# A change to a kernel

A Trainium2 kernel in raw Bass. Each change is traced through the code before it is run; then its result is given, and at the end why.

## The inputs

The reference program's inputs, by name, type and shape:

~~~text
x: float32 [128, 32, 512]
itok_B_78_3631: int32 [128]
itok_B_0_15: int32 [128]
itok_B_2_6: int32 [128]
L0_cond_log_dt: float32 [32]
L0_cond_C: float32 [32, 64, 2]
L0_cond_log_A_real: float32 [32, 64]
L0_cond_A_imag: float32 [32, 64]
L0_cond_D: float32 [32]
L1_cond_weights: float32 [16, 32, 32]
L2_cond_weights: float32 [16, 32, 32]
L3_cond_W_gate: float32 [1376, 512]
L3_cond_W_up: float32 [1376, 512]
L3_cond_W_down: float32 [512, 1376]
L3_cond_A_gate: float32 [1, 16, 16, 512]
L3_cond_B_gate: float32 [1, 16, 1376, 16]
L3_cond_A_up: float32 [1, 16, 16, 512]
L3_cond_B_up: float32 [1, 16, 1376, 16]
L3_cond_A_down: float32 [1, 16, 16, 1376]
L3_cond_B_down: float32 [1, 16, 512, 16]
~~~

## The kernel

This version passes the check below.

~~~python
import math
from contextlib import ExitStack
import concourse.bass as bass
from concourse import mybir
ALU = mybir.AluOpType
ACT = mybir.ActivationFunctionType
F32 = mybir.dt.float32
F32R = mybir.dt.float32r
I32 = mybir.dt.int32
SP, ACTE = mybir.EngineType.SP, mybir.EngineType.Activation
B, C, T = 128, 32, 512
NS = 64
NCOND = 16
F = 1376
NA, RANK = 16, 16
P = 128
KT = T // P
FT = -(-F // P)
FTAIL = F - (FT - 1) * P
FP = FT * P
UI, UN = 32, T // 32
GB = P // C
NG = 2
BB = NG * GB
TB = BB * C
NBLK = B // BB
WGU = 2 * KT * FP
WCOLS = WGU + FT * T
NWC = 8
WC = WCOLS // NWC
NW0 = 1
NWP = 4
BJ = 2
BCH = [list(range(j, min(j + BJ, FT))) for j in range(0, FT, BJ)]
WA, WAD, WB, WBD = RANK * 2 * KT, RANK * FT, FT * 2 * P, T
XJ = (4, 7)
WBDJ = {1: (0, 1), 2: (2, 3), 3: (4, 5), 4: (6, 7)}
AGJ = {6: (0, 1, 2), 7: (3, 4, 5), 8: (6, 7)}
AGSJ = 9
BDJ = 5
CHJ = {2 * c - 1: c for c in range(2, len(BCH))}
MIXJ = (6, 9)
RESJ = 1
ROUND = 12582912.0
PIC = 3.1415925
C1 = 6.28125
C2 = 2.0 * math.pi - C1
L1 = 0.693359375
L2 = math.log(2.0) - L1
K_ID, K_BLK = 0, 128
K_N = 384
K_T, K_PU, K_PV, K_S = 0, 512, 528, 560
K_PN = 568
UCOLS, VCOLS = C * UN, C * UI
X_SB = UCOLS
X_SBH = UCOLS + C
X_COS = UCOLS + 2 * C
X_CB = X_COS + UCOLS
X_V = X_CB + C
X_N = X_V + VCOLS
def cond_resid_kernel(nc, xT, x, lens, idx, ssm, dskip, cst, cstp, w1t, w2, wall, ta, tad, tb, tbd, out):
    kpad = nc.dram_tensor("kpad", (C, P + T), F32, kind="Internal").ap()
    x1p = nc.dram_tensor("x1p", (B * C, T), F32, kind="Internal").ap()
    tm_d = nc.dram_tensor("tm_d", (NCOND, C, 2, C), F32, kind="Internal").ap()
    x1p_bct = x1p.rearrange("(b c) t -> b c t", c=C)
    ctx = ExitStack()
    with ctx:
        def sem(name):
            return ctx.enter_context(nc.semaphore(name))
        def sbin(stack):
            return lambda name, shape, dt=F32: stack.enter_context(nc.sbuf_tensor(name, shape, dt))
        ps = ctx.enter_context(nc.psum_tensor("ps", [P, 8, 512], F32))
        acc = [ps[:, g, :] for g in range(NG)]
        x3p = [ps[:, 2 + g, :] for g in range(NG)]
        wk = [ps[:, 4 + n, :] for n in range(2)]
        la = ps[:, 6, :]
        tdp = ps[:, 7, 0:TB]
        yp = [ps[:, n, :] for n in range(4)]
        kp = [ps[0:UN, 6 + n, :] for n in range(2)]
        wmp = ps[0:C, 5, :]
        def split_buffers(name, shape):
            hi = sbin(ctx)(name + "_hi", shape, F32R)
            with ExitStack() as raw_only:
                raw = sbin(raw_only)(name + "_raw", shape)
            return hi, raw, sbin(ctx)(name + "_lo", shape, F32R)
        sb = sbin(ctx)
        cs = sb("cs", [P, K_N])
        ixs = sb("ixs", [1, 2 * B], I32)
        leni = sb("leni", [P, 1], I32)
        lenf = sb("lenf", [P, 1])
        w_hi, w_raw, w_lo = split_buffers("w", [P, WCOLS])
        wres = [w_hi[:], w_lo[:]]
        conv = ExitStack()
        prep = ExitStack()
        sb = sbin(prep)
        csp = sb("csp", [P, K_PN])
        pk = sb("pk", [P, 5, C])
        dsk = sb("dsk", [1, C])
        xs = sb("xs", [P, X_N])
        kk = sb("kk", [P, X_N])
        ex = sb("ex", [P, UCOLS + VCOLS])
        sm = sb("sm", [P, 24, C])
        two_k = sb("two_k", [P, 2, C], I32)
        zer = sb("zer", [C, P])
        kf = sb("kf", [UN, C, UI])
        wms = sb("wms", [C, NCOND, 2, C])
        w1s = sb("w1s", [C, NCOND, C])
        w2s = sb("w2s", [C, NCOND, C])
        prep.close()
        sb = sbin(conv)
        us = [sb("us_hi", [P, 4, KT * B], F32R), sb("us_lo", [P, 4, KT * B], F32R)]
        ts_ = [sb("ts_hi", [P, 4, T], F32R), sb("ts_lo", [P, 4, T], F32R)]
        yo = sb("yo", [P, 4, T])
        tr = sb("tr", [P, 4, T])
        ur = sb("ur", [P, 4, KT * B])
        mk = sb("mk", [P, T])
        conv.close()
        sb = sbin(ctx)
        adg_hi, adg_raw, adg_lo = split_buffers("adg", [P, BB * WAD])
        bg_hi, bg_raw, bg_lo = split_buffers("bg", [P, 2, BJ * 2 * P])
        bdg_hi, bdg_raw, bdg_lo = split_buffers("bdg", [P, WBD])
        x1s = [sb("x1_hi", [P, T], F32R), sb("x1_lo", [P, T], F32R)]
        x3n = sb("x3n", [P, NG, T])
        xres = sb("xres", [P, NG, T])
        x3s = [sb("x3_hi", [P, KT, TB], F32R), sb("x3_lo", [P, KT, TB], F32R)]
        tsb = sb("tsb", [P, 2, TB])
        th = [sb("t_hi", [P, 2, TB], F32R), sb("t_lo", [P, 2, TB], F32R)]
        sg = sb("sg", [P, 2, TB])
        ac = [sb("act_hi", [P, 2, TB], F32R), sb("act_lo", [P, 2, TB], F32R)]
        tdm = sb("tdm", [P, TB])
        tdt = [sb("tdt_hi", [P, TB], F32R), sb("tdt_lo", [P, TB], F32R)]
        ag_hi, ag_raw, ag_lo = split_buffers("ag", [P, BB * WA])
        io = sb("io", [P, 2, T])
        wbd = sb("wbd", [P, NG, 2, P], F32R)
        names = """pk cst cstp small lens w12 zer kf kst kout wm wms tst u0 u1 tt0 tt1
            a1 da dch ph ex tg kuv kps uhi thi usp0 usp1 usp2 usp3 tsp0 tsp1 tsp2 tsp3 whi wlo wlv y0 y1 y2 y3
            ev0 ev1 ev2 ev3 yst0 yst1 done ag aghi aglo adg adhi adlo b0 b1 bhi blo bdg bdhi bdlo wbd
            xin xr xsum x1hi x1lo x3mm x3n x3t res x3hi x3lo la tm th tl gu silu mul ahi alo down
            tdone tdm tdth tdtl accd evac ost wz""".split() + [f"wl{n}" for n in range(NWC)]
        s = {n: sem("s_" + n) for n in names}
        def at(eng, value):
            return value if isinstance(value, int) else eng.snap(value)
        wgu = [w[:, 0:WGU].rearrange("p (u k f) -> p u k f", u=2, k=KT) for w in wres]
        wdn = [w[:, WGU:WCOLS].rearrange("p (j t) -> p j t", j=FT) for w in wres]
        ident = cs[:, K_ID:K_ID + P]
        blk = cs[:, K_BLK:K_BLK + TB]
        tvals = csp[:, K_T:K_T + T]
        def load_toeplitz(eng, h, p):
            src = kpad[bass.ds(h, 2), 0:T] if not isinstance(h, int) else kpad[h:h + 2, 0:T]
            src = bass.AP(src.tensor, src.offset, [[1, P], [P + T, 2], [1, T]])
            eng.dma_start(tr[:, 2 * p:2 * p + 2, :], src).then_inc(s[f"tt{p}"], 16)
        def rows_of(b):
            return b // GB, (b % GB) * C, (b % GB + 1) * C
        def entries(engine, i, which, count):
            row = ixs[0:1, bass.ds((i * 2 + which) * BB, BB)]
            _, values = nc.values_load_multi_w_load_instructions(row, engines=(engine,), min_val=0, max_val=count - 1)
            return [bass.ds(v, 1) for v in values]
        def load_ag(eng, e, batches):
            for b in batches:
                eng.dma_start(ag_raw[:, b * WA:(b + 1) * WA], ta[e[b]].rearrange("a p w -> (a p) w")
                              ).then_inc(s["ag"], 16)
        def load_wbd(eng, e, batches):
            for b in batches:
                g, p0, p1 = rows_of(b)
                eng.dma_start(wbd[p0:p1, g, :, p0:p1].bitcast(F32), tm_d[e[b]].rearrange("a c l d -> (a c) l d")
                              ).then_inc(s["wbd"], 16)
        pu = csp[:, K_PU:K_PU + UN]
        pv = csp[:, K_PV:K_PV + UI]
        def outer(eng, dst, col, powers, n):
            return eng.tensor_tensor(dst.rearrange("p (h n) -> p h n", n=n),
                                     sm[:, col, :].unsqueeze(2).to_broadcast([P, C, n]),
                                     powers.unsqueeze(1).to_broadcast([P, C, n]), ALU.mult)
        def w_cols(n):
            return slice(n * WC, (n + 1) * WC)
        block = ctx.enter_context(nc.Block())
        @block.sync
        def _(sp):
            sp.dma_start(pk[:], ssm).then_inc(s["pk"], 16)
            sp.dma_start(csp[:], cstp).then_inc(s["cstp"], 16)
            sp.dma_start(cs[:], cst).then_inc(s["cst"], 16)
            sp.dma_start(w1s[:], w1t).then_inc(s["w12"], 16)
            sp.dma_start(w2s[:], w2).then_inc(s["w12"], 16)
            sp.dma_start(dsk[:], dskip).then_inc(s["small"], 16)
            sp.dma_start(leni[:], lens).then_inc(s["lens"], 16)
            sp.dma_start(ixs[:], idx).then_inc(s["small"], 16)
            for p in range(2):
                sp.dma_start(ur[:, 2 * p:2 * p + 2, :], xT[2 * p:2 * p + 2].rearrange("c p w -> p c w")
                             ).then_inc(s[f"u{p}"], 16)
            for n in range(NWC - 1):
                sp.dma_start(w_raw[:, w_cols(n)], wall[:, w_cols(n)]).then_inc(s[f"wl{n}"], 16)
            sp.wait_ge(s["wms"], 2)
            sp.dma_start(tm_d.rearrange("s c l d -> c s l d"), wms[:]).then_inc(s["tst"], 16)
            sp.wait_ge(s["small"], 32)
            first_mixes, first_adapters = entries(SP, 0, 1, NCOND), entries(SP, 0, 0, NA)
            sp.wait_ge(s["wz"], 1)
            sp.wait_ge(s["tst"], 16)
            load_wbd(sp, first_mixes, range(BB))
            def conv_io(it, first, last):
                nxt = [at(sp, it * 4 + 4 + 2 * p) for p in range(2)]
                here = [at(sp, it * 4 + 2 * p) for p in range(2)]
                def load_u(p):
                    sp.wait_ge(s[f"usp{2 * p}"], it + 1)
                    sp.wait_ge(s[f"usp{2 * p + 1}"], it + 1)
                    sp.dma_start(ur[:, 2 * p:2 * p + 2, :],
                                 xT[bass.ds(nxt[p], 2)].rearrange("c p w -> p c w")).then_inc(s[f"u{p}"], 16)
                if first:
                    load_u(0)
                    load_u(1)
                    load_ag(sp, first_adapters, range(BB))
                    sp.dma_start(io[:, 1, :], x[0:P, :]).then_inc(s["xin"], 16)
                for p in range(2):
                    if not last:
                        if not first:
                            load_u(p)
                        sp.wait_ge(s[f"tsp{2 * p}"], it + 1)
                        sp.wait_ge(s[f"tsp{2 * p + 1}"], it + 1)
                        load_toeplitz(sp, nxt[p], p)
                    sp.wait_ge(s[f"ev{2 * p}"], it + 1)
                    sp.wait_ge(s[f"ev{2 * p + 1}"], it + 1)
                    sp.dma_start(x1p_bct[:, bass.ds(here[p], 2), :], yo[:, 2 * p:2 * p + 2, :]
                                 ).then_inc(s[f"yst{p}"], 16)
            conv_io(0, True, False)
            with sp.Fori(1, C // 4 - 1) as it:
                conv_io(it, False, False)
            conv_io(C // 4 - 1, False, True)
            sp.wait_ge(s["yst0"], 16 * C // 4)
            sp.wait_ge(s["yst1"], 16 * C // 4)
            sp.dma_start(io[:, 0, :], x1p[0:P, :]).then_inc(s["xin"], 16)
            sp.wait_ge(s["done"], 3)
            def load_adg(e, free):
                if free is not None:
                    sp.wait_ge(*free)
                for b in range(BB):
                    sp.dma_start(adg_raw[:, b * WAD:(b + 1) * WAD], tad[e[b]].rearrange("a p w -> (a p) w")
                                 ).then_inc(s["adg"], 16)
            def load_b(e, c, free):
                if free is not None:
                    sp.wait_ge(*free)
                o, w = BCH[c][0] * 2 * P, len(BCH[c]) * 2 * P
                for b in range(BB):
                    sp.dma_start(bg_raw[b * RANK:(b + 1) * RANK, c % 2, 0:w],
                                 tb[e[b], :, o:o + w].rearrange("a k w -> (a k) w")).then_inc(s[f"b{c % 2}"], 16)
            def load_bdg(e, free):
                if free is not None:
                    sp.wait_ge(*free)
                for b in range(BB):
                    sp.dma_start(bdg_raw[b * RANK:(b + 1) * RANK, :], tbd[e[b]].rearrange("a k w -> (a k) w")
                                 ).then_inc(s["bdg"], 16)
            def load_x(i, g, stored=None):
                first = at(sp, i * TB + g * P)
                if stored is not None:
                    sp.wait_ge(s["ost"], stored)
                if g > 0:
                    sp.wait_ge(s["x1lo"], i * NG + g)
                sp.dma_start(io[:, 0, :], x1p[bass.ds(first, P), :]).then_inc(s["xin"], 16)
                sp.dma_start(io[:, 1, :], x[bass.ds(first, P), :]).then_inc(s["xin"], 16)
            def store_out(i):
                first = [at(sp, i * TB + g * P) for g in range(NG)]
                for g in range(NG):
                    sp.wait_ge(s["evac"], (i + 1) * NG + g + 1)
                    sp.dma_start(out[bass.ds(first[g], P), :], io[:, g, :]).then_inc(s["ost"], 16)
            def block_io(i, first, last):
                e = entries(SP, i, 0, NA)
                if first:
                    sp.dma_start(xres[:, 0, :], x1p[P:2 * P, :]).then_inc(s["xr"], 16)
                    sp.dma_start(xres[:, 1, :], x[P:2 * P, :]).then_inc(s["xr"], 16)
                load_b(e, 0, None if first else (s["gu"], (i - 1) * FT + BCH[-2][-1] + 1))
                load_b(e, 1, None if first else (s["gu"], i * FT))
                load_adg(e, None if first else (s["tdone"], i))
                load_bdg(e, None if first else (s["accd"], i))
                if not first:
                    store_out(i - 1)
                for c in range(2, len(BCH)):
                    load_b(e, c, (s["gu"], i * FT + BCH[c - 2][-1] + 1))
                    if c < 4 and not last:
                        load_x(i + 1, c - 2, i * 16 * NG if c == 2 and not first else None)
            block_io(0, True, False)
            with sp.Fori(1, NBLK - 1) as i:
                block_io(i, False, False)
            block_io(NBLK - 1, False, True)
            store_out(NBLK - 1)
            sp.wait_ge(s["ost"], 16 * NG * NBLK)
        @block.gpsimd
        def _(pool):
            nc.gpsimd.memset(zer[:], 0.0).then_inc(s["zer"], 1)
            nc.gpsimd.memset(wbd[:].bitcast(F32), 0.0).then_inc(s["wz"], 1)
            pool.wait_ge(s["da"], 1)
            pool.wait_ge(s["cstp"], 16)
            outer(nc.gpsimd, ex[:, 0:UCOLS], 2, pu, UN)
            outer(nc.gpsimd, ex[:, UCOLS:], 2, pv, UI).then_inc(s["ex"], 1)
            pool.wait_ge(s["w12"], 32)
            pool.wait_ge(s["cst"], 16)
            idc = cs[0:C, K_ID:K_ID + C].unsqueeze(1).to_broadcast([C, NCOND, C])
            nc.gpsimd.tensor_tensor(w1s[:], w1s[:], idc, ALU.add).then_inc(s["kst"], 1)
            nc.gpsimd.tensor_tensor(w2s[:], w2s[:], idc, ALU.add).then_inc(s["kst"], 1)
            def w_low(n):
                pool.wait_ge(s["whi"], n + 1)
                nc.gpsimd.tensor_tensor(w_lo[:, w_cols(n)], w_raw[:, w_cols(n)], w_hi[:, w_cols(n)].bitcast(F32),
                                        ALU.subtract).then_inc(s["wlo"], 1)
            w_low(0)
            pool.wait_ge(s["tg"], 1)
            nc.gpsimd.tensor_tensor(xs[:, X_V:X_N], xs[:, X_V:X_N], ex[:, UCOLS:], ALU.mult).then_inc(s["kuv"], 1)
            for n in range(1, NWP):
                w_low(n)
            def lows(it):
                for k in range(4):
                    pool.wait_ge(s["thi"], it * 4 + k + 1)
                    nc.gpsimd.tensor_tensor(ts_[1][:, k, :], tr[:, k, :], ts_[0][:, k, :].bitcast(F32),
                                            ALU.subtract).then_inc(s[f"tsp{k}"], 1)
            with pool.Fori(0, C // 4) as it:
                lows(it)
            for k in range(4):
                pool.wait_ge(s[f"tsp{k}"], C // 4)
            pool.wait_ge(s["yst0"], 16 * C // 4)
            pool.wait_ge(s["yst1"], 16 * C // 4)
            pool.sem_inc(s["done"], 1)
            pool.wait_ge(s["done"], 3)
            def block_sum(i, g):
                pool.wait_ge(s["xin"], (i * NG + g) * 32)
                nc.gpsimd.tensor_tensor(io[:, 0, :], io[:, 0, :], io[:, 1, :], ALU.add).then_inc(s["xsum"], 1)
                pool.wait_ge(s["x1hi"], i * NG + g + 1)
                nc.gpsimd.tensor_tensor(x1s[1][:], io[:, 0, :], x1s[0][:].bitcast(F32),
                                        ALU.subtract).then_inc(s["x1lo"], 1)
            def ag_low(i):
                pool.wait_ge(s["aghi"], i + 1)
                nc.gpsimd.tensor_tensor(ag_lo[:], ag_raw[:], ag_hi[:].bitcast(F32), ALU.subtract
                                        ).then_inc(s["aglo"], 1)
            def bdg_low(i):
                pool.wait_ge(s["bdhi"], i + 1)
                nc.gpsimd.tensor_tensor(bdg_lo[:], bdg_raw[:], bdg_hi[:].bitcast(F32), ALU.subtract
                                        ).then_inc(s["bdlo"], 1)
            ag_low(0)
            for n in range(NWP + 2, NWC):
                w_low(n)
            def lows3(i, last):
                for j in range(FT):
                    m = P if j < FT - 1 else FTAIL
                    pool.wait_ge(s["ahi"], i * FT + j + 1)
                    nc.gpsimd.tensor_tensor(ac[1][0:m, j % 2, :], sg[0:m, j % 2, :], ac[0][0:m, j % 2, :].bitcast(F32),
                                            ALU.subtract).then_inc(s["alo"], 1)
                    if j in XJ and not last:
                        block_sum(i + 1, XJ.index(j))
                    if j == BDJ:
                        bdg_low(i)
                    if j == AGSJ and not last:
                        ag_low(i + 1)
            with pool.Fori(0, NBLK - 1) as i:
                lows3(i, False)
            lows3(NBLK - 1, True)
        @block.scalar
        def _(act):
            def w_high(chunks):
                for n in chunks:
                    act.wait_ge(s[f"wl{n}"], 16)
                    nc.scalar.activation(w_hi[:, w_cols(n)], w_raw[:, w_cols(n)], ACT.Copy).then_inc(s["whi"], 1)
            act.wait_ge(s["zer"], 1)
            act.dma_start(kpad[:, 0:P - 1], zer[:, 0:P - 1]).then_inc(s["kout"], 16)
            act.wait_ge(s["ex"], 1)
            nc.scalar.activation(sm[:, 4, :], sm[:, 2, :], ACT.Tanh, scale=0.5).then_inc(s["a1"], 1)
            nc.scalar.activation(ex[:], ex[:], ACT.Exp).then_inc(s["a1"], 1)
            w_high(range(0, NW0))
            act.wait_ge(s["ph"], 1)
            for lo, hi, off in ((0, X_COS, None), (X_COS, X_V, K_S + 4), (X_V, X_N, K_S + 3)):
                last = nc.scalar.activation(xs[:, lo:hi], xs[:, lo:hi], ACT.Sin,
                                            **({} if off is None else {"bias": csp[:, off:off + 1]}))
            last.then_inc(s["tg"], 1)
            act.wait_ge(s["wm"], 1)
            wm3 = wmp.rearrange("c (s d) -> c s d", d=C)
            nc.scalar.activation(wms[:, :, 0, :].bitcast(F32R), wm3, ACT.Copy).then_inc(s["wms"], 1)
            w_high(range(NW0, NWC - 1))
            act.wait_ge(s["kf"], 1)
            act.dma_start(kpad[:, P - 1:P - 1 + T].rearrange("h (i j) -> i h j", j=UI), kf[:]).then_inc(s["kout"], 16)
            for k in range(4):
                act.wait_ge(s[f"u{k // 2}"], 16)
                nc.scalar.activation(us[0][:, k, :], ur[:, k, :], ACT.Copy).then_inc(s["uhi"], 1)
            act.wait_ge(s["kout"], 32)
            act.wait_ge(s["tst"], 16)
            for p in range(2):
                load_toeplitz(act, 2 * p, p)
            act.dma_start(w_raw[:, w_cols(NWC - 1)], wall[:, w_cols(NWC - 1)]).then_inc(s[f"wl{NWC - 1}"], 16)
            def highs(it, first):
                for k in range(4):
                    if not first:
                        act.wait_ge(s[f"u{k // 2}"], it * 16 + 16)
                        act.wait_ge(s[f"y{k}"], it)
                        nc.scalar.activation(us[0][:, k, :], ur[:, k, :], ACT.Copy).then_inc(s["uhi"], 1)
                    act.wait_ge(s[f"tt{k // 2}"], it * 16 + 16)
                    nc.scalar.activation(ts_[0][:, k, :], tr[:, k, :], ACT.Copy).then_inc(s["thi"], 1)
            highs(0, True)
            w_high((NWC - 1,))
            with act.Fori(1, C // 4) as it:
                highs(it, False)
            for k in range(4):
                act.wait_ge(s[f"y{k}"], C // 4)
            act.sem_inc(s["done"], 1)
            act.wait_ge(s["done"], 3)
            def x1_hi(i, g, first=False, xin=io):
                act.wait_ge(s["xsum"], i * NG + g + 1)
                if not first:
                    act.wait_ge(s["x3mm"], i * NG + g)
                nc.scalar.activation(x1s[0][:], xin[:, 0, :], ACT.Copy).then_inc(s["x1hi"], 1)
            def x3_copy(i, g, first=False):
                act.wait_ge(s["x3mm"], i * NG + g + 1)
                if not first:
                    act.wait_ge(s["res"], i)
                nc.scalar.activation(x3n[:, g, :], x3p[g], ACT.Copy).then_inc(s["x3n"], 1)
            def residual(i):
                act.wait_ge(s["evac"], (i + 1) * NG)
                nc.scalar.activation(xres[:], x3n[:], ACT.Copy).then_inc(s["res"], 1)
            def ag_hi_(i):
                act.wait_ge(s["ag"], (i + 1) * 16 * BB)
                nc.scalar.activation(ag_hi[:], ag_raw[:], ACT.Copy).then_inc(s["aghi"], 1)
            def adg_hi_(i):
                act.wait_ge(s["adg"], (i + 1) * 16 * BB)
                nc.scalar.activation(adg_hi[:], adg_raw[:], ACT.Copy).then_inc(s["adhi"], 1)
            def bdg_hi_(i):
                act.wait_ge(s["bdg"], (i + 1) * 16 * BB)
                nc.scalar.activation(bdg_hi[:], bdg_raw[:], ACT.Copy).then_inc(s["bdhi"], 1)
            def b_hi(i, c):
                w = len(BCH[c]) * 2 * P
                act.wait_ge(s[f"b{c % 2}"], (i * (len(BCH) // 2) + c // 2 + 1) * 16 * BB)
                nc.scalar.activation(bg_hi[:, c % 2, 0:w], bg_raw[:, c % 2, 0:w], ACT.Copy).then_inc(s["bhi"], 1)
            def x3_hi(i):
                for g in range(NG):
                    act.wait_ge(s["x3t"], i * NG + g + 1)
                    nc.scalar.activation(x3s[0][:, :, g * P:(g + 1) * P],
                                         x3p[g].rearrange("p (k n) -> p k n", k=KT), ACT.Copy).then_inc(s["x3hi"], 1)
            def t_hi(i):
                act.wait_ge(s["tm"], i + 1)
                nc.scalar.activation(th[0][:], tsb[:], ACT.Copy).then_inc(s["th"], 1)
            def act_tile(i, j):
                m = P if j < FT - 1 else FTAIL
                act.wait_ge(s["gu"], i * FT + j + 1)
                nc.scalar.activation(sg[0:m, j % 2, :], wk[j % 2][0:m, 0:TB], ACT.Silu).then_inc(s["silu"], 1)
                act.wait_ge(s["mul"], i * FT + j + 1)
                nc.scalar.activation(ac[0][0:m, j % 2, :], sg[0:m, j % 2, :], ACT.Copy).then_inc(s["ahi"], 1)
            ag_hi_(0)
            x1_hi(0, 0, True)
            x3_copy(0, 0, True)
            x1_hi(0, 1, xin=xres)
            x3_copy(0, 1, True)
            x3_hi(0)
            b_hi(0, 0)
            t_hi(0)
            act_tile(0, 0)
            b_hi(0, 1)
            adg_hi_(0)
            def act_block(i, last):
                for j in range(1, FT):
                    act_tile(i, j)
                    if j in CHJ:
                        b_hi(i, CHJ[j])
                    if j == RESJ:
                        residual(i)
                    if j == BDJ:
                        bdg_hi_(i)
                    if last:
                        continue
                    if j == 1:
                        conds = entries(ACTE, i + 1, 1, NCOND)
                    if j == 4:
                        adapters = entries(ACTE, i + 1, 0, NA)
                    if j in WBDJ:
                        load_wbd(act, conds, WBDJ[j])
                    if j in AGJ:
                        load_ag(act, adapters, AGJ[j])
                    if j in XJ:
                        x1_hi(i + 1, XJ.index(j))
                    if j in MIXJ:
                        x3_copy(i + 1, MIXJ.index(j))
                    if j == AGSJ:
                        ag_hi_(i + 1)
                if not last:
                    x3_hi(i + 1)
                    b_hi(i + 1, 0)
                    t_hi(i + 1)
                act.wait_ge(s["tdm"], i + 1)
                nc.scalar.activation(tdt[0][:], tdm[:], ACT.Copy).then_inc(s["tdth"], 1)
                if not last:
                    act_tile(i + 1, 0)
                    b_hi(i + 1, 1)
                if not last:
                    adg_hi_(i + 1)
            with act.Fori(0, NBLK - 1) as i:
                act_block(i, False)
            act_block(NBLK - 1, True)
        @block.vector
        def _(dve):
            chain = [0]
            def link(ins):
                chain[0] += 1
                ins.then_inc(s["dch"], 1)
                dve.wait_ge(s["dch"], chain[0])
            V = nc.vector
            def w_low(n):
                dve.wait_ge(s["whi"], n + 1)
                V.tensor_tensor(w_lo[:, w_cols(n)], w_raw[:, w_cols(n)], w_hi[:, w_cols(n)].bitcast(F32),
                                ALU.subtract).then_inc(s["wlv"], 1)
            def v(n):
                return sm[:, n, :]
            DT, EA, A_, BI, TH = 0, 1, 2, 3, 4
            aim, cr, ci = pk[:, 2, :], pk[:, 3, :], pk[:, 4, :]
            dve.wait_ge(s["pk"], 16)
            ek, er, eq, e0 = sm[:, 5:7, :], sm[:, 7:9, :], sm[:, 9:11, :], sm[:, 11:13, :]
            link(V.tensor_scalar(e0, pk[:, 0:2, :], 87.0, -87.0, ALU.min, ALU.max))
            link(V.tensor_scalar(ek, e0, 1.0 / math.log(2.0), ROUND, ALU.mult, ALU.add))
            link(V.tensor_scalar(ek, ek, -ROUND, None, ALU.add))
            link(V.scalar_tensor_tensor(out=er, in0=ek, scalar=-L1, in1=e0, op0=ALU.mult, op1=ALU.add))
            V.tensor_scalar(two_k[:], ek, 127.0, 2.0 ** 23, ALU.add, ALU.mult)
            link(V.scalar_tensor_tensor(out=er, in0=ek, scalar=-L2, in1=er, op0=ALU.mult, op1=ALU.add))
            link(V.tensor_scalar(eq, er, 1.0 / 5040.0, None, ALU.mult))
            for n in range(6, 0, -1):
                link(V.scalar_tensor_tensor(out=eq, in0=eq, scalar=1.0 / math.factorial(n), in1=er, op0=ALU.add,
                                            op1=ALU.mult))
            link(V.scalar_tensor_tensor(out=sm[:, 0:2, :], in0=eq, scalar=1.0, in1=two_k[:].bitcast(F32),
                                        op0=ALU.add, op1=ALU.mult))
            V.scalar_tensor_tensor(out=v(A_), in0=v(EA), scalar=-1.0, in1=v(DT), op0=ALU.mult, op1=ALU.mult
                                   ).then_inc(s["da"], 1)
            link(V.tensor_tensor(v(BI), aim, v(DT), ALU.mult))
            dve.wait_ge(s["cstp"], 16)
            outer(V, xs[:, 0:UCOLS], BI, pu, UN)
            outer(V, xs[:, X_COS:X_COS + UCOLS], BI, pu, UN)
            outer(V, xs[:, X_V:X_N], BI, pv, UI)
            V.tensor_copy(xs[:, X_SB:X_SB + C], v(BI))
            V.tensor_copy(xs[:, X_CB:X_CB + C], v(BI))
            link(V.tensor_scalar(xs[:, X_SBH:X_SBH + C], v(BI), 0.5, None, ALU.mult))
            i2p = 1.0 / (2.0 * math.pi)
            col = [csp[:, K_S + n:K_S + n + 1] for n in range(8)]
            parts = ((0, X_COS, 0.0, PIC, -PIC), (X_COS, X_V, 0.25, PIC - math.pi / 2, -PIC - math.pi / 2),
                     (X_V, X_N, col[2], col[5], col[6]))
            for lo, hi, turn, _, _ in parts:
                last = V.tensor_scalar(kk[:, lo:hi], xs[:, lo:hi], i2p, turn, ALU.mult, ALU.add)
            link(last)
            link(V.tensor_scalar(kk[:], kk[:], ROUND, -ROUND, ALU.add, ALU.add))
            for c in (C1, C2):
                link(V.scalar_tensor_tensor(out=xs[:], in0=kk[:], scalar=-c, in1=xs[:], op0=ALU.mult, op1=ALU.add))
            for lo, hi, _, top, bottom in parts:
                last = V.tensor_scalar(xs[:, lo:hi], xs[:, lo:hi], top, bottom, ALU.min, ALU.max)
            last.then_inc(s["ph"], 1)
            dve.wait_ge(s["lens"], 16)
            link(V.tensor_copy(lenf[:], leni[:]))
            link(V.tensor_scalar(mk[:], tvals, lenf[:, 0:1], None, ALU.is_lt))
            dve.wait_ge(s["a1"], 2)
            OM, RC, EM, A2, I2, ER, EI, GR, GI, TR_, TI = 5, 6, 7, 8, 9, 10, 11, 12, 13, 14, 15
            T1, T2, PP, QQ, XA, XB = 16, 17, 18, 19, 20, 22
            def pair(n):
                return sm[:, n:n + 2, :]
            def twice(a):
                return a.unsqueeze(1).to_broadcast([P, 2, C])
            V.tensor_tensor(v(A2), v(EA), v(EA), ALU.mult)
            V.tensor_tensor(v(T1), aim, aim, ALU.mult)
            link(V.tensor_scalar(v(OM), v(TH), -1.0, 1.0, ALU.mult, ALU.add))
            V.tensor_tensor(v(A2), v(A2), v(T1), ALU.add)
            link(V.reciprocal(v(RC), v(OM)))
            V.reciprocal(v(I2), v(A2))
            link(V.scalar_tensor_tensor(out=v(EM), in0=v(TH), scalar=2.0, in1=v(RC), op0=ALU.mult, op1=ALU.mult))
            dve.wait_ge(s["tg"], 1)
            sb_, cb, sbh = xs[:, X_SB:X_SB + C], xs[:, X_CB:X_CB + C], xs[:, X_SBH:X_SBH + C]
            V.tensor_tensor(v(T1), sbh, sbh, ALU.mult)
            V.scalar_tensor_tensor(out=v(EI), in0=v(EM), scalar=1.0, in1=sb_, op0=ALU.add, op1=ALU.mult)
            link(V.tensor_tensor(v(ER), v(EM), cb, ALU.mult))
            link(V.scalar_tensor_tensor(out=v(ER), in0=v(T1), scalar=-2.0, in1=v(ER), op0=ALU.mult, op1=ALU.add))
            V.tensor_tensor(pair(XA), pair(ER), twice(aim), ALU.mult)
            link(V.tensor_tensor(pair(XB), pair(ER), twice(v(EA)), ALU.mult))
            V.tensor_tensor(v(GR), v(XA + 1), v(XB), ALU.subtract)
            link(V.scalar_tensor_tensor(out=v(GI), in0=v(XB + 1), scalar=-1.0, in1=v(XA), op0=ALU.mult,
                                        op1=ALU.subtract))
            link(V.tensor_tensor(pair(GR), pair(GR), twice(v(I2)), ALU.mult))
            V.tensor_tensor(pair(XA), pair(GR), twice(cr), ALU.mult)
            link(V.tensor_tensor(pair(XB), pair(GR), twice(ci), ALU.mult))
            V.tensor_tensor(v(TR_), v(XA), v(XB + 1), ALU.subtract)
            link(V.tensor_tensor(v(TI), v(XA + 1), v(XB), ALU.add))
            sre, sim = csp[:, K_S:K_S + 1], csp[:, K_S + 1:K_S + 2]
            V.tensor_scalar(v(T1), v(TI), sim, None, ALU.mult)
            link(V.tensor_scalar(v(T2), v(TR_), sim, None, ALU.mult))
            V.scalar_tensor_tensor(out=v(PP), in0=v(TR_), scalar=sre, in1=v(T1), op0=ALU.mult, op1=ALU.subtract)
            link(V.scalar_tensor_tensor(out=v(QQ), in0=v(TI), scalar=sre, in1=v(T2), op0=ALU.mult, op1=ALU.add))
            us3 = kk[:, 0:UCOLS].rearrange("p (h n) -> p h n", n=UN)
            uc3 = kk[:, UCOLS:2 * UCOLS].rearrange("p (h n) -> p h n", n=UN)
            V.tensor_tensor(us3, xs[:, 0:UCOLS].rearrange("p (h n) -> p h n", n=UN),
                            v(QQ).unsqueeze(2).to_broadcast([P, C, UN]), ALU.mult)
            link(V.tensor_tensor(uc3, xs[:, X_COS:X_COS + UCOLS].rearrange("p (h n) -> p h n", n=UN),
                                 v(PP).unsqueeze(2).to_broadcast([P, C, UN]), ALU.mult))
            link(V.tensor_tensor(kk[:, 0:UCOLS], kk[:, UCOLS:2 * UCOLS], kk[:, 0:UCOLS], ALU.subtract))
            V.tensor_tensor(kk[:, 0:UCOLS], kk[:, 0:UCOLS], ex[:, 0:UCOLS], ALU.mult).then_inc(s["kuv"], 1)
            dve.wait_ge(s["wms"], 1)
            V.tensor_tensor(wms[:, :, 1, :].bitcast(F32R), wmp.rearrange("c (s d) -> c s d", d=C),
                            wms[:, :, 0, :], ALU.subtract).then_inc(s["wms"], 1)
            for n in range(2):
                dve.wait_ge(s["kps"], n + 1)
                last = V.tensor_scalar(kf[:].rearrange("i h j -> i (h j)")[:, n * 512:(n + 1) * 512], kp[n], 2.0,
                                       None, ALU.mult)
            link(last)
            dve.wait_ge(s["small"], 32)
            d0 = kf[0:1, :, 0:1].rearrange("i h j -> i (h j)")
            V.tensor_tensor(d0, d0, dsk[:], ALU.add).then_inc(s["kf"], 1)
            w_low(NWP)
            def evac(it, first):
                def u_low(k):
                    dve.wait_ge(s["uhi"], it * 4 + k + 1)
                    V.tensor_tensor(us[1][:, k, :], ur[:, k, :], us[0][:, k, :].bitcast(F32),
                                    ALU.subtract).then_inc(s[f"usp{k}"], 1)
                def out_of_psum(k):
                    dve.wait_ge(s[f"y{k}"], it + 1)
                    if not first:
                        dve.wait_ge(s[f"yst{k // 2}"], it * 16)
                    V.tensor_tensor(yo[:, k, :], yp[k], mk[:], ALU.mult).then_inc(s[f"ev{k}"], 1)
                if first:
                    for k in range(4):
                        u_low(k)
                    w_low(NWP + 1)
                    out_of_psum(0)
                else:
                    u_low(0)
                    u_low(1)
                    u_low(2)
                    out_of_psum(0)
                    u_low(3)
                out_of_psum(1)
                out_of_psum(2)
                out_of_psum(3)
            evac(0, True)
            with dve.Fori(1, C // 4) as it:
                evac(it, False)
            dve.wait_ge(s["ev3"], C // 4)
            for k in range(4):
                dve.wait_ge(s[f"usp{k}"], C // 4)
            dve.sem_inc(s["done"], 1)
            dve.wait_ge(s["done"], 3)
            dve.sem_inc(s["evac"], NG)
            def x3_lo(i):
                for g in range(NG):
                    dve.wait_ge(s["x3hi"], i * NG + g + 1)
                    V.tensor_tensor(x3s[1][:, :, g * P:(g + 1) * P], x3p[g].rearrange("p (k n) -> p k n", k=KT),
                                    x3s[0][:, :, g * P:(g + 1) * P].bitcast(F32), ALU.subtract
                                    ).then_inc(s["x3lo"], 1)
            def t_mask(i):
                dve.wait_ge(s["la"], i + 1)
                V.tensor_tensor(tsb[:], la.rearrange("p (u n) -> p u n", u=2),
                                blk.unsqueeze(1).to_broadcast([P, 2, TB]), ALU.mult).then_inc(s["tm"], 1)
            def t_low(i):
                dve.wait_ge(s["th"], i + 1)
                V.tensor_tensor(th[1][:], tsb[:], th[0][:].bitcast(F32), ALU.subtract).then_inc(s["tl"], 1)
            def b_low(i, c):
                w = len(BCH[c]) * 2 * P
                dve.wait_ge(s["bhi"], i * len(BCH) + c + 1)
                V.tensor_tensor(bg_lo[:, c % 2, 0:w], bg_raw[:, c % 2, 0:w],
                                bg_hi[:, c % 2, 0:w].bitcast(F32), ALU.subtract).then_inc(s["blo"], 1)
            def adg_low(i):
                dve.wait_ge(s["adhi"], i + 1)
                V.tensor_tensor(adg_lo[:], adg_raw[:], adg_hi[:].bitcast(F32), ALU.subtract
                                ).then_inc(s["adlo"], 1)
            def act_mul(i, j):
                m = P if j < FT - 1 else FTAIL
                dve.wait_ge(s["silu"], i * FT + j + 1)
                V.tensor_tensor(sg[0:m, j % 2, :], sg[0:m, j % 2, :], wk[j % 2][0:m, TB:2 * TB], ALU.mult
                                ).then_inc(s["mul"], 1)
            for g, (xin, loaded) in enumerate(((io, "xin"), (xres, "xr"))):
                dve.wait_ge(s[loaded], 32)
                V.tensor_tensor(xin[:, 0, :], xin[:, 0, :], xin[:, 1, :], ALU.add).then_inc(s["xsum"], 1)
                dve.wait_ge(s["x1hi"], g + 1)
                V.tensor_tensor(x1s[1][:], xin[:, 0, :], x1s[0][:].bitcast(F32), ALU.subtract).then_inc(s["x1lo"], 1)
            x3_lo(0)
            b_low(0, 0)
            t_mask(0)
            t_low(0)
            act_mul(0, 0)
            b_low(0, 1)
            adg_low(0)
            def dve_block(i, last):
                for j in range(1, FT):
                    act_mul(i, j)
                    if j in CHJ:
                        b_low(i, CHJ[j])
                if not last:
                    x3_lo(i + 1)
                    b_low(i + 1, 0)
                dve.wait_ge(s["tdone"], i + 1)
                V.tensor_tensor(tdm[:], tdp, blk, ALU.mult).then_inc(s["tdm"], 1)
                if not last:
                    t_mask(i + 1)
                    t_low(i + 1)
                dve.wait_ge(s["tdth"], i + 1)
                V.tensor_tensor(tdt[1][:], tdm[:], tdt[0][:].bitcast(F32), ALU.subtract).then_inc(s["tdtl"], 1)
                if not last:
                    act_mul(i + 1, 0)
                    b_low(i + 1, 1)
                dve.wait_ge(s["accd"], i + 1)
                dve.wait_ge(s["res"], i + 1)
                for g in range(NG):
                    V.tensor_tensor(io[:, g, :], acc[g], xres[:, g, :], ALU.add).then_inc(s["evac"], 1)
                if not last:
                    adg_low(i + 1)
            with dve.Fori(0, NBLK - 1) as i:
                dve_block(i, False)
            dve_block(NBLK - 1, True)
        @block.tensor
        def _(pe):
            mm = nc.tensor.matmul
            pe.wait_ge(s["kst"], 2)
            for c in range(NCOND):
                last = mm(wmp[:, c * C:(c + 1) * C], w1s[:, c, :], w2s[:, c, :], start=True, stop=True)
            last.then_inc(s["wm"], 1)
            pe.wait_ge(s["kuv"], 2)
            for h in range(C):
                n, o = h // (C // 2), h % (C // 2) * UI
                last = mm(kp[n][:, o:o + UI], kk[:, h * UN:(h + 1) * UN],
                          xs[:, X_V + h * UI:X_V + (h + 1) * UI], start=True, stop=True)
                if (h + 1) % (C // 2) == 0:
                    last.then_inc(s["kps"], 1)
            PASSES = ((0, 0), (0, 1), (1, 0))
            def conv_block(it, first):
                for k in range(4):
                    pe.wait_ge(s[f"usp{k}"], it + 1)
                    pe.wait_ge(s[f"tsp{k}"], it + 1)
                    if not first:
                        pe.wait_ge(s[f"ev{k}"], it)
                    for c in range(KT):
                        for a, b in PASSES:
                            last = mm(yp[k][:, c * P:T], us[a][:, k, c * P:(c + 1) * P], ts_[b][:, k, 0:T - c * P],
                                      start=(c == 0 and a + b == 0), stop=(c == KT - 1 and a == 1))
                    last.then_inc(s[f"y{k}"], 1)
            conv_block(0, True)
            with pe.Fori(1, C // 4) as it:
                conv_block(it, False)
            def mix(i, g):
                pe.wait_ge(s["x1lo"], i * NG + g + 1)
                pe.wait_ge(s["wbd"], (i + 1) * 16 * BB)
                for n, (a, b) in enumerate(PASSES):
                    last = mm(x3p[g], wbd[:, g, a, :], x1s[b][:], start=(n == 0), stop=(n == 2))
                last.then_inc(s["x3mm"], 1)
            def transposes(i, g):
                pe.wait_ge(s["x3n"], i * NG + g + 1)
                for k in range(KT):
                    last = nc.tensor.transpose(x3p[g][:, k * P:(k + 1) * P], x3n[:, g, k * P:(k + 1) * P], ident)
                last.then_inc(s["x3t"], 1)
            def lora_a(i):
                for u in range(2):
                    for k in range(KT):
                        for a, b in PASSES:
                            w = (ag_hi[:], ag_lo[:])[a].rearrange("p (n w) -> p n w", w=2 * KT)[:, :, u * KT + k]
                            last = mm(la[:, u * TB:(u + 1) * TB], w, x3s[b][:, k, :],
                                      start=(u == 0 and k == 0 and a + b == 0), stop=(k == KT - 1 and a == 1),
                                      skip_group_check=True)
                last.then_inc(s["la"], 1)
            def gate_up(i, j):
                m = P if j < FT - 1 else FTAIL
                c = j // BJ
                out_ = [wk[j % 2][0:m, u * TB:(u + 1) * TB] for u in range(2)]
                for u in range(2):
                    for k in range(KT):
                        for a, b in PASSES:
                            mm(out_[u], wgu[a][:, u, k, j * P:j * P + m], x3s[b][:, k, :],
                               start=(u == 0 and k == 0 and a + b == 0), stop=False, skip_group_check=True)
                if j == 0:
                    pe.wait_ge(s["tl"], i + 1)
                if j % BJ == 0:
                    pe.wait_ge(s["blo"], i * len(BCH) + c + 1)
                for u in range(2):
                    for a, b in PASSES:
                        o = (j % BJ * 2 + u) * P
                        rows = (bg_hi[:, c % 2, o:o + m], bg_lo[:, c % 2, o:o + m])[a]
                        last = mm(out_[u], rows, th[b][:, u, :],
                                  start=False, stop=(u == 1 and a == 1), skip_group_check=True)
                last.then_inc(s["gu"], 1)
            def down(i, j):
                m = P if j < FT - 1 else FTAIL
                act_ = [ac[n][0:m, j % 2, :] for n in range(2)]
                adv = [a.rearrange("p (n j) -> p n j", j=FT)[:, :, j]
                       for a in (adg_hi[0:m, :], adg_lo[0:m, :])]
                def project(a, b):
                    for g in range(NG):
                        mm(acc[g], act_[a][:, g * P:(g + 1) * P], wdn[b][0:m, j, :],
                           start=(j == 0 and a + b == 0), stop=False, skip_group_check=True)
                project(0, 0)
                project(0, 1)
                pe.wait_ge(s["alo"], i * FT + j + 1)
                project(1, 0)
                if j == 0:
                    pe.wait_ge(s["adlo"], i + 1)
                for a, b in PASSES:
                    last = mm(tdp, adv[a], act_[b], start=(j == 0 and a + b == 0),
                              stop=(j == FT - 1 and a == 1), skip_group_check=True)
                last.then_inc(s["tdone" if j == FT - 1 else "down"], 1)
            def lora_b_down(i):
                for g in range(NG):
                    for a, b in PASSES:
                        rows = (bdg_hi[:], bdg_lo[:])[b]
                        last = mm(acc[g], tdt[a][:, g * P:(g + 1) * P], rows, start=False, stop=(a == 1),
                                  skip_group_check=True)
                last.then_inc(s["accd"], 1)
            for g in range(NG):
                mix(0, g)
                transposes(0, g)
            pe.wait_ge(s["x3lo"], NG)
            pe.wait_ge(s["aglo"], 1)
            lora_a(0)
            pe.wait_ge(s["wlo"], NWP)
            pe.wait_ge(s["wlv"], 2)
            gate_up(0, 0)
            pe.wait_ge(s["wlo"], NWC - 2)
            def pe_block(i, last):
                for j in range(1, FT):
                    if j >= 2:
                        pe.wait_ge(s["mul"], i * FT + j - 1)
                    gate_up(i, j)
                    if j == 1:
                        pe.wait_ge(s["evac"], (i + 1) * NG)
                    if j - 1 in MIXJ and not last:
                        transposes(i + 1, MIXJ.index(j - 1))
                    pe.wait_ge(s["ahi"], i * FT + j)
                    down(i, j - 1)
                    if j in MIXJ and not last:
                        mix(i + 1, MIXJ.index(j))
                pe.wait_ge(s["ahi"], i * FT + FT)
                down(i, FT - 1)
                if not last:
                    pe.wait_ge(s["x3lo"], i * NG + 2 * NG)
                    pe.wait_ge(s["aglo"], i + 2)
                    lora_a(i + 1)
                if not last:
                    pe.wait_ge(s["mul"], i * FT + FT)
                    gate_up(i + 1, 0)
                pe.wait_ge(s["tdtl"], i + 1)
                pe.wait_ge(s["bdlo"], i + 1)
                lora_b_down(i)
            with pe.Fori(0, NBLK - 1) as i:
                pe_block(i, False)
            pe_block(NBLK - 1, True)
def kernel(**inputs):
    import numpy as np
    import concourse.bacc as bacc
    from concourse import mybir as mb
    from concourse.bass_utils import run_bass_kernel_spmd
    g = {k: np.ascontiguousarray(v) for k, v in inputs.items()}
    x = g["x"]
    xT = x.transpose(1, 2, 0).reshape(C, KT, P, B)[:, :, ::-1].transpose(0, 2, 1, 3).reshape(C, P, KT * B)
    def twice(a):
        return np.concatenate([a.T, a.T], axis=0)
    ssm = np.stack([np.broadcast_to(g["L0_cond_log_dt"], (P, C)), twice(g["L0_cond_log_A_real"]),
                    twice(g["L0_cond_A_imag"]), twice(g["L0_cond_C"][..., 0]), twice(g["L0_cond_C"][..., 1])], axis=1)
    cst = np.zeros((P, K_N), np.float32)
    cst[:, K_ID:K_ID + P] = np.eye(P)
    cst[:, K_BLK:K_BLK + TB] = 0.5 * np.kron(np.eye(BB), np.ones((RANK, C)))
    cstp = np.zeros((P, K_PN), np.float32)
    cstp[:, K_T:K_T + T] = np.arange(T)
    cstp[:, K_PU:K_PU + UN] = UI * np.arange(UN)
    cstp[:, K_PV:K_PV + UI] = np.arange(UI)
    cstp[:NS, K_S] = 1.0
    cstp[NS:, K_S + 1] = 1.0
    cstp[:NS, K_S + 2] = 0.25
    cstp[:NS, K_S + 3] = np.pi / 2
    cstp[:, K_S + 4] = np.pi / 2
    cstp[:, K_S + 5] = PIC - cstp[:, K_S + 3]
    cstp[:, K_S + 6] = -PIC - cstp[:, K_S + 3]
    def hidden(w):
        o = np.zeros((P, KT, FP), np.float32)
        o[:, :, :F] = w.T.reshape(KT, P, F).transpose(1, 0, 2)
        return o.reshape(P, KT * FP)
    wd = np.zeros((FP, T), np.float32)
    wd[:F] = g["L3_cond_W_down"].T
    wall = np.concatenate([hidden(g["L3_cond_W_gate"]), hidden(g["L3_cond_W_up"]),
                           wd.reshape(FT, P, T).transpose(1, 0, 2).reshape(P, FT * T)], axis=1)
    a2 = np.stack([g["L3_cond_A_gate"][0], g["L3_cond_A_up"][0]], axis=1)
    ta = a2.reshape(NA, 2, RANK, KT, P).transpose(0, 4, 2, 1, 3).reshape(NA, P, WA)
    ad = np.zeros((NA, RANK, FP), np.float32)
    ad[:, :, :F] = g["L3_cond_A_down"][0]
    tad = ad.reshape(NA, RANK, FT, P).transpose(0, 3, 1, 2).reshape(NA, P, WAD)
    b2 = np.zeros((NA, RANK, 2, FP), np.float32)
    b2[:, :, 0, :F] = g["L3_cond_B_gate"][0].transpose(0, 2, 1)
    b2[:, :, 1, :F] = g["L3_cond_B_up"][0].transpose(0, 2, 1)
    tb = b2.reshape(NA, RANK, 2, FT, P).transpose(0, 1, 3, 2, 4).reshape(NA, RANK, WB)
    tbd = g["L3_cond_B_down"][0].transpose(0, 2, 1)
    arrays = {
        "xT": xT, "x": x.reshape(B * C, T), "lens": g["itok_B_78_3631"].reshape(B, 1),
        "idx": np.stack([g["itok_B_2_6"].reshape(NBLK, BB), g["itok_B_0_15"].reshape(NBLK, BB)],
                        axis=1).reshape(1, 2 * B),
        "ssm": ssm,
        "dskip": g["L0_cond_D"].reshape(1, C), "cst": cst, "cstp": cstp, "w1t": g["L1_cond_weights"].transpose(2, 0, 1),
        "w2": g["L2_cond_weights"].transpose(1, 0, 2), "wall": wall, "ta": ta, "tad": tad, "tb": tb, "tbd": tbd,
    }
    nc = bacc.Bacc("TRN2", target_bir_lowering=False, num_devices=1)
    feeds, args = {}, []
    for name, a in arrays.items():
        a = np.ascontiguousarray(a)
        feeds["in_" + name] = a
        args.append(nc.dram_tensor("in_" + name, a.shape, mb.dt.from_np(a.dtype), kind="ExternalInput").ap())
    args.append(nc.dram_tensor("out_x", (B * C, T), mb.dt.from_np(np.dtype("float32")), kind="ExternalOutput").ap())
    cond_resid_kernel(nc, *args)
    r = run_bass_kernel_spmd(nc, [feeds], core_ids=[0])
    return r.results[0]["out_x"].reshape(B, C, T)
~~~

## The check

Each version is built for the chip and then run in the instruction-level simulator with its race detector on. The run must end, and the outputs must be finite and agree with the reference within bounds. A version can fail by a data race, a semaphore race, a deadlock, NaN or inf, wrong values, a read of memory that it has not written, or a refusal by the build. The simulator fills memory that was never written with NaN and refuses most reads of bytes that still belong to an earlier tile. The race detector takes semaphore waits and drains, with what follows from them, as order. Queue order serves between TensorE's matmuls and transposes, except in the row-tile case below; on another engine it does not order a compute instruction's write after an earlier compute instruction's read, whatever the distance. It also counts as data races, when nothing orders them, two engines on one PSUM bank and 32-partition quadrant, reads included; two matmuls from different row tiles of one tiling mode into one bank and quadrant; and two Pool instructions in which different Q7 cores both read or both write the same 16 partitions, the cores being counted from each operand's start partition. A wait on an engine's compute instruction covers its earlier compute instructions. Most reads of SBUF or PSUM bytes last written under another tensor's name are refused, padding included.

## Change 1, to the kernel above

~~~diff
--- before.py
+++ after.py
@@ -738,7 +738,7 @@
                 for u in range(2):
                     for k in range(KT):
                         for a, b in PASSES:
-                            w = (ag_hi[:], ag_lo[:])[a].rearrange("p (n w) -> p n w", w=2 * KT)[:, :, u * KT + k]
+                            w = (ag_hi[:], ag_lo[:])[a].rearrange("p (b w r) -> p b w r", w=2 * KT, r=RANK)[:, :, u * KT + k, :]
                             last = mm(la[:, u * TB:(u + 1) * TB], w, x3s[b][:, k, :],
                                       start=(u == 0 and k == 0 and a + b == 0), stop=(k == KT - 1 and a == 1),
                                       skip_group_check=True)
@@ -766,7 +766,7 @@
             def down(i, j):
                 m = P if j < FT - 1 else FTAIL
                 act_ = [ac[n][0:m, j % 2, :] for n in range(2)]
-                adv = [a.rearrange("p (n j) -> p n j", j=FT)[:, :, j]
+                adv = [a.rearrange("p (b j r) -> p b j r", j=FT, r=RANK)[:, :, j, :]
                        for a in (adg_hi[0:m, :], adg_lo[0:m, :])]
                 def project(a, b):
                     for g in range(NG):
@@ -862,10 +862,10 @@
     wall = np.concatenate([hidden(g["L3_cond_W_gate"]), hidden(g["L3_cond_W_up"]),
                            wd.reshape(FT, P, T).transpose(1, 0, 2).reshape(P, FT * T)], axis=1)
     a2 = np.stack([g["L3_cond_A_gate"][0], g["L3_cond_A_up"][0]], axis=1)
-    ta = a2.reshape(NA, 2, RANK, KT, P).transpose(0, 4, 2, 1, 3).reshape(NA, P, WA)
+    ta = a2.reshape(NA, 2, RANK, KT, P).transpose(0, 4, 1, 3, 2).reshape(NA, P, WA)
     ad = np.zeros((NA, RANK, FP), np.float32)
     ad[:, :, :F] = g["L3_cond_A_down"][0]
-    tad = ad.reshape(NA, RANK, FT, P).transpose(0, 3, 1, 2).reshape(NA, P, WAD)
+    tad = ad.reshape(NA, RANK, FT, P).transpose(0, 3, 2, 1).reshape(NA, P, WAD)
     b2 = np.zeros((NA, RANK, 2, FP), np.float32)
     b2[:, :, 0, :F] = g["L3_cond_B_gate"][0].transpose(0, 2, 1)
     b2[:, :, 1, :F] = g["L3_cond_B_up"][0].transpose(0, 2, 1)
~~~

### Trace

1. Hunks in order.
 - `lora_a`: the stationary operand `w`, taken from `ag_hi`/`ag_lo` ([128, BB*WA]), is viewed as "p (b w r)" instead of "p (n w)"; it feeds `la`, PSUM bank 6.
 - `down`: `adv`, from `adg_hi`/`adg_lo` ([128, BB*WAD]), is viewed as "p (b j r)" instead of "p (n j)"; it feeds `tdp`, bank 7.
 - Host `ta`: transpose (0,4,2,1,3) becomes (0,4,1,3,2).
 - Host `tad`: transpose (0,3,1,2) becomes (0,3,2,1).
 - No semaphore, buffer size or loop changes.

2. Constants. T=512, P=128, KT=4; FT=ceil(1376/128)=11, FTAIL=1376-1280=96; GB=4, NG=2, BB=8, TB=256. WA=16*2*4=128 and WAD=16*11=176. `ag` has 1024 columns and `adg` has 1408.

3. Does the host `ta` layout match the new view? `a2` is (NA,2,RANK,T), reshaped to (NA,2,RANK,KT,P). Permutation (0,4,1,3,2) gives (NA,P,2,KT,RANK), so the element for (u,k,r) stands at (u*4+k)*16+r in its 128-wide row. The view with w=8 and r=16 derives b=1024/128=8, and index `u * KT + k` selects offset b*128+(u*4+k)*16+r. The two agree. For u=0,k=0 the columns are b*128+0..15; for u=1,k=0 they start at b*128+64; for u=1,k=3 at b*128+112, the last being 7*128+127=1023, inside the tensor.

4. Is the output row order kept? Formerly column n of the stationary was n=b*16+r at offset n*8+w. The new operand [128, 8, 16] walks b then r, so its 128 columns are again b*16+r. `t_mask` multiplies `la` by `blk`, whose host form is `np.kron(np.eye(BB), np.ones((RANK, C)))` with row b*16+r. `load_b` puts adapter rows at `b * RANK:(b + 1) * RANK`. Row meaning is unchanged for both consumers.

5. Does `tad` match? `ad.reshape(NA, RANK, FT, P).transpose(0, 3, 2, 1)` gives (NA,P,FT,RANK), so (j,r) stands at j*16+r. The view with j=11 and r=16 derives b=1408/176=8 and picks b*176+j*16+r. Trip j=0 takes b*176+0..15; j=5 takes b*176+80..95; j=10 takes b*176+160..175, the last being 7*176+175=1407. At j=10, m=96 and `adg_hi[0:m, :]` limits partitions before the rearrangement, matching `act_` with 96 partitions. `tdp` receives 128 rows b*16+r, masked by the same `blk`, then multiplied against `bdg` rows loaded at `b * RANK`. This closes.

6. DMA shapes. `ta[e[b]].rearrange("a p w -> (a p) w")` still yields [128,128] into `b * WA:(b + 1) * WA`, and `tad` yields [128,176] into `b * WAD`. Those lines depend only on WA and WAD, which are unchanged, and each row stays one contiguous run. `entries` indices are unaffected.

7. High and low parts. `ag_hi_`, `ag_low`, `adg_hi_` and `adg_low` operate on the whole tensors elementwise, so permuting columns inside a row leaves hi/lo pairs matched. No other reader of `ta` or `tad` order is printed.

8. Is a stationary operand with two free dimensions legal? Dim 0 is still the partition with one row step, and later dims step inside the partition, [128,8],[1,16] or [176,8],[1,16]. The Trainium skill's SBUF page describes an operand as a start address with step/count pairs in a 4-D layout, which holds this pattern, and the steps are far below 32768. The free count is 128, the stationary limit. The start offsets are multiples of 16 four-byte elements, so they are aligned. Could the slice collapse wrongly? b and r cannot merge into one stride, as 16 differs from 128 and 176, so the operand stays three-dimensional. A builder check insisting on a 2-D stationary is not printed; the output shape [128,256] fits by free size. This remains the residual doubt.

9. Ordering. `lora_a` still follows `pe.wait_ge(s["aglo"], ...)`, and `adv` is still first used after `pe.wait_ge(s["adlo"], i + 1)`. `ag_hi` reuse and `adg` reuse follow the same PE instructions, `la` and `tdone`. Start and stop flags and banks 6 and 7 are identical, and no access spans a new bank or row tile.

10. Weighing. The host layouts and the device views change in agreement, and every selected byte lies within its own tensor. The riskiest new access is the 8x16 stationary pattern in `mm(tdp, adv[a], act_[b], ...)`, closed by the matching `transpose(0, 3, 2, 1)` and by the operand's room for several free dimensions. The forecast is a pass, with refusal by the builder over the stationary shape as the only noticeable alternative.

Verdict before the run: it passes the check (chance of passing: 90 in 100).

### Result

The version was refused by the build.

~~~text
AssertionError: matmul: the stationary operand (lhsT) lowers to [[1024, 128], [128, 8], [1, 16]], which must be a [K, M] pattern with exactly one free dimension (got 3 dims including the partition dim); slice or rearrange lhsT so its free dims merge (the compiler back end: "RHS AP can only have one free dimension")
  line 889, in kernel: cond_resid_kernel(nc, *args)
  line 697, in cond_resid_kernel: @block.tensor
  line 797, in _: lora_a(0)
  line 742, in lora_a: last = mm(la[:, u * TB:(u + 1) * TB], w, x3s[b][:, k, :],
~~~

## Trying a fix

The build refuses the first `mm` of `lora_a(0)`. Its `w` lowers to [1024, 128], [128, 8], [1, 16]: partition, batch (step WA) and rank. A stationary operand may have one free dimension, and 128 is not 8 x ... of the inner run: merging needs a batch step of 16. The changed view line for `w` sets this off. The changed `adv` has the same slip, with batch step WAD = 176. A repair can keep the host's rank-innermost order and place the eight batches' runs of 16 side by side. The loads can do this: `load_ag` and `load_adg` write batch b into a "w b r" or "j b r" view. Elementwise splits need no change, and each operand becomes 128 adjacent columns.

~~~diff
--- before.py
+++ after.py
@@ -158,5 +158,6 @@
         def load_ag(eng, e, batches):
             for b in batches:
-                eng.dma_start(ag_raw[:, b * WA:(b + 1) * WA], ta[e[b]].rearrange("a p w -> (a p) w")
+                eng.dma_start(ag_raw[:].rearrange("p (w b r) -> p w b r", b=BB, r=RANK)[:, :, b, :],
+                              ta[e[b]].rearrange("a p (w r) -> (a p) w r", r=RANK)
                               ).then_inc(s["ag"], 16)
         def load_wbd(eng, e, batches):
@@ -232,5 +233,6 @@
                     sp.wait_ge(*free)
                 for b in range(BB):
-                    sp.dma_start(adg_raw[:, b * WAD:(b + 1) * WAD], tad[e[b]].rearrange("a p w -> (a p) w")
+                    sp.dma_start(adg_raw[:].rearrange("p (j b r) -> p j b r", b=BB, r=RANK)[:, :, b, :],
+                                 tad[e[b]].rearrange("a p (j r) -> (a p) j r", r=RANK)
                                  ).then_inc(s["adg"], 16)
             def load_b(e, c, free):
@@ -739,5 +741,5 @@
                     for k in range(KT):
                         for a, b in PASSES:
-                            w = (ag_hi[:], ag_lo[:])[a].rearrange("p (b w r) -> p b w r", w=2 * KT, r=RANK)[:, :, u * KT + k, :]
+                            w = (ag_hi[:], ag_lo[:])[a].rearrange("p (w n) -> p w n", w=2 * KT)[:, u * KT + k, :]
                             last = mm(la[:, u * TB:(u + 1) * TB], w, x3s[b][:, k, :],
                                       start=(u == 0 and k == 0 and a + b == 0), stop=(k == KT - 1 and a == 1),
@@ -767,5 +769,5 @@
                 m = P if j < FT - 1 else FTAIL
                 act_ = [ac[n][0:m, j % 2, :] for n in range(2)]
-                adv = [a.rearrange("p (b j r) -> p b j r", j=FT, r=RANK)[:, :, j, :]
+                adv = [a.rearrange("p (j n) -> p j n", j=FT)[:, j, :]
                        for a in (adg_hi[0:m, :], adg_lo[0:m, :])]
                 def project(a, b):
~~~

Both stationary operands become [1, 128] per partition, columns still b*16+r, so `blk` and the B rows match. The eight loads cover all 1024 and 1408 columns without overlap, and counts and waits stay. New is the loads' three-dimensional form, [128, 8, 16] and [128, 11, 16], which `load_wbd` already uses with a dynamic index. At most 88 data runs fall to each DMA engine, far below the limit. A refusal of those patterns is the remaining small risk. Chance of passing: 91 in 100.

The patched version passed the check.

The run confirms that both stationary views build and that the outputs, waits and races pass; the patched version was not run on a chip. The patch cures the fault and keeps the host order, but each load now writes 8 (`ag`) or 11 (`adg`) runs of 16 elements per partition, where it wrote a single run before. In the first try, "128 is not 8 x ... of the inner run" is garbled: the batch step is 128 elements, the inner run 16.

## Why change 1 failed

The deciding rule comes from the message: the stationary operand is a [K, M] pattern with one free dimension, so batch and rank have to merge into one stride. Before the change they did. In "p (n w) -> p n w" the index n was already b*16+r, and the slice left 128 columns at stride 8, or at stride 11 for `adv`.

On a chip. The build refuses this version, so no program exists and nothing reaches a chip.

The trace in hindsight. Step 8 went wrong. It worked out the pattern exactly, "[128,8],[1,16]", and that the two dims cannot merge, then judged it legal from the Trainium skill's SBUF page on the 4-D tensor layout. That page gives the general form of an operand; the step assumed that a matmul's stationary side may use all of it. It left a doubt about a 2-D stationary, and step 10 then called the access closed "by the operand's room for several free dimensions".

The printed code gave a pointer: in the passing kernel the stationary operands, such as `wgu[a][:, u, k, j * P:j * P + m]` or the strided "p (n w)" slice, reduce to one free dim. The edit's two views, `w` and `adv`, brought in a second. Steps 3 and 5, on the agreement of host layout and view, hold.

To carry over. When a change re-views a matmul's stationary operand, write out its step/count pairs after slicing and check that the free dims merge into one stride; a general multi-dim operand form does not settle it for lhsT.
